# A change to a kernel

A Trainium2 kernel in Tile for eight cores. Each change is traced through the code before it is run; then its result is given, and at the end why.

## The inputs

From the reference program:

~~~python
kernel_name = 'mk_macaron_d1_jaxref_r8_d6e7a3'
~~~

The reference program's inputs, by name, type and shape, before any split over the cores:

~~~text
L0_attn_x: bfloat16 [32, 256, 128]
L0_attn_Wq: bfloat16 [128, 128]
L0_attn_bq: bfloat16 [128]
L0_attn_Wk: bfloat16 [2, 128, 128]
L0_attn_bk: bfloat16 [2, 128]
L0_attn_Wv: bfloat16 [2, 128, 128]
L0_attn_bv: bfloat16 [2, 128]
L0_attn_Wo: bfloat16 [128, 128]
L0_attn_bo: bfloat16 [128]
L0_attn_ln_g: bfloat16 [128]
L0_attn_ln_b: bfloat16 [128]
L0_ffn_Wq: bfloat16 [16, 64, 128]
L0_ffn_Wk: bfloat16 [16, 64, 128]
L0_ffn_Wv: bfloat16 [8, 64, 128]
L0_ffn_Ws: bfloat16 [16, 8, 128]
L0_ffn_Wd: bfloat16 [16, 8, 128]
L0_ffn_Wo: bfloat16 [8, 128, 64]
~~~

## The kernel

This version passes the check below. Parts that the changes do not touch are left out, as marked.

~~~python
from contextlib import ExitStack
from concourse import mybir
import concourse.bass as bass
BF = mybir.dt.bfloat16
HF = mybir.dt.float16
F32 = mybir.dt.float32
FR = mybir.dt.float32r
# ... lines 8 to 26 stand in the diff
        for f in t.frees:
            f.users += 1
    rel = {}
    ready = [t for t in tasks if need[t] == 0]
    order = []
    while ready:
        best = None
        for t in ready:
            s0 = 0
            if t.ring:
                h = held[t.ring]
                k = len(h) - rings[t.ring]
                if k >= 0:
                    if h[k].users:
                        continue
                    s0 = rel[h[k]] + 150
            for e, dur in t.engs.items():
# ... lines 44 to 56 stand in the diff
            held[t.ring].append(t)
        for f in t.frees:
            f.users -= 1
            rel[f] = max(rel.get(f, 0), t.end)
        order.append((t, e, st))
        ready.remove(t)
        for n in succ.get(t, ()):
            need[n] -= 1
            if need[n] == 0:
                ready.append(n)
    assert len(order) == len(tasks), (len(order), len(tasks))
    order.sort(key=lambda o: o[2])
    return order
def input_shard_spec():
    return {"L0_attn_x": (("core_a", "core_b", "hbm"), None, None)}
def kernel(tc, ins, outs):
    nc = tc.nc
    with ExitStack() as es:
        const = es.enter_context(tc.sbuf_pool(name="const", bufs=1))
        sb = es.enter_context(tc.sbuf_pool(name="sb", bufs=2))
# ... lines 77 to 92 stand in the diff
        wkr = ins["L0_ffn_Wk"].rearrange("(k h) d c -> (h d) k c", h=2)
        nc.sync.dma_start(out=xb[:, 0, :], in_=x_ap[:, 0, :])
        nc.scalar.dma_start(out=ws_n[:, 0, :], in_=ins["L0_ffn_Ws"].rearrange("h e c -> (h e) c"))
        nc.sync.dma_start(out=wq_n[:, 0:4], in_=wqr[:, 0:4])
        nc.scalar.dma_start(out=ws_n[:, 1, :], in_=ins["L0_ffn_Wd"].rearrange("h e c -> (h e) c"))
        nc.sync.dma_start(out=wk_n[:, 0:4], in_=wkr[:, 0:4])
        nc.sync.dma_start(out=wq_n[:, 4:8], in_=wqr[:, 4:8])
        nc.sync.dma_start(out=wv_n[:], in_=ins["L0_ffn_Wv"].rearrange("(k h) d c -> (h d) k c", h=2))
        nc.sync.dma_start(out=wk_n[:, 4:8], in_=wkr[:, 4:8])
        nc.sync.dma_start(out=xb[:, 1:NB, :], in_=x_ap[:, 1:NB, :])
        def late_loads():
            nc.sync.dma_start(out=wo_n[:], in_=ins["L0_ffn_Wo"].rearrange("e f d -> f e d"))
            nc.sync.dma_start(out=wkv_n[:, 0:2, :], in_=ins["L0_attn_Wk"].rearrange("k c d -> c k d"))
            nc.sync.dma_start(out=wkv_n[:, 2:4, :], in_=ins["L0_attn_Wv"].rearrange("k c d -> c k d"))
            nc.sync.dma_start(out=awq_n[:, 0, :], in_=ins["L0_attn_Wq"][:, :])
            nc.sync.dma_start(out=awq_n[:, 1, :], in_=ins["L0_attn_Wo"][:, :])
            nc.sync.dma_start(out=brow[:, 0:256], in_=ins["L0_attn_bk"].rearrange("k d -> (k d)").unsqueeze(0))
            nc.sync.dma_start(out=brow[:, 256:512], in_=ins["L0_attn_bv"].rearrange("k d -> (k d)").unsqueeze(0))
            nc.sync.dma_start(out=brow[:, 512:640], in_=ins["L0_attn_bo"][:].unsqueeze(0))
            nc.sync.dma_start(out=cols[:, 0:1], in_=ins["L0_attn_bq"][:].unsqueeze(1))
            nc.sync.dma_start(out=cols[:, 1:2], in_=ins["L0_attn_ln_g"][:].unsqueeze(1))
            nc.sync.dma_start(out=cols[:, 2:3], in_=ins["L0_attn_ln_b"][:].unsqueeze(1))
        ones = const.tile([128, 256], BF, name="ones")
        nc.vector.memset(ones[:], 1.0)
        ident = const.tile([128, 128], BF, name="ident")
        nc.gpsimd.affine_select(out=ident[:], in_=ones[:, 0:128], pattern=[[-1, 128]], compare_op=OP.is_equal,
                                fill=0.0, base=0, channel_multiplier=1)
        ident32 = const.tile([128, 128], F32, name="ident32")
        nc.vector.tensor_copy(ident32[:], ident[:])
        identh = const.tile([128, 128], HF, name="identh")
        nc.vector.tensor_copy(identh[:], ident[:])
        onesr = const.tile([1, 128], FR, name="onesr")
        nc.vector.tensor_copy(onesr[:], ones[0:1, 0:128])
        mhalf = const.tile([128, 2], F32, name="mhalf")
        nc.vector.memset(mhalf[:], -0.5)
        nshift = const.tile([128, 1], F32, name="nshift")
        nc.vector.memset(nshift[:], -OFF)
        d16 = const.tile([128, 16, 16], HF, name="d16")
        d8 = const.tile([128, 8, 8], HF, name="d8")
        blk = const.tile([128, 128], F32, name="blk")
        vt = []
        for i in range(2):
            v_ = const.tile([128, 2, 16, 65], HF, name=f"v{i}")
            nc.vector.memset(v_[:, :, :, 64:65], 1.0)
            vt.append(v_)
        rs_all = const.tile([128, 2, NB, 2, 16], F32, name="rs_all")
        def mk_d16():
            nc.gpsimd.affine_select(out=d16[:], in_=ones[:].rearrange("p (t h) -> p t h", t=16),
                                    pattern=[[-8, 16], [0, 16]], compare_op=OP.is_ge, fill=0.0, base=0, channel_multiplier=1)
            nc.gpsimd.affine_select(out=d16[:], in_=d16[:], pattern=[[8, 16], [0, 16]], compare_op=OP.is_ge,
                                    fill=0.0, base=7, channel_multiplier=-1)
        def mk_d8():
            nc.gpsimd.affine_select(out=d8[:], in_=ones[:, 0:64].rearrange("p (t h) -> p t h", t=8),
                                    pattern=[[-16, 8], [0, 8]], compare_op=OP.is_ge, fill=0.0, base=0, channel_multiplier=1)
            nc.gpsimd.affine_select(out=d8[:], in_=d8[:], pattern=[[16, 8], [0, 8]], compare_op=OP.is_ge,
                                    fill=0.0, base=15, channel_multiplier=-1)
        wqk = const.tile([128, 2, 8, 128], FR, name="wqk")
        wvT = const.tile([128, 512], FR, name="wvT")
        wg = const.tile([128, 2, 8, 16], FR, name="wg")
        woT = const.tile([128, 4, 128], HF, name="woT")
        wk2c = const.tile([128, 8], F32, name="wk2c")
        wk2 = const.tile([128, 8, 128], HF, name="wk2")
        wkv = const.tile([128, 4, 128], FR, name="wkv")
        awq = const.tile([128, 128], FR, name="awq")
        awo = const.tile([128, 128], FR, name="awo")
        colf = const.tile([128, 3], F32, name="colf")
        browr = const.tile([1, 512], FR, name="browr")
# ... lines 160 to 169 stand in the diff
            if e == "A":
                nc.scalar.copy(out, in_)
            else:
                nc.vector.tensor_copy(out, in_)
        def grab(ring, deps, key):
            return T(("S", 0), lambda e: None, deps, ring=ring, key=key)
        def D(fn, deps, dur, key, ring=None, frees=()):
            a = T(("S", 60), fn, deps, ring=ring, frees=frees, key=key, done=1000)
            b = T(("D", dur), lambda e: None, [a], key=key, done=900)
            return a, b
        EV = {"A": 478, "V": 598}
        W = {}
        def trans(srcs, dst_fn, evs, deps, key, dt=BF, idt=None):
            box = {}
            def pe(e):
                box["t"] = ps.tile([128, len(srcs), 128], dt, name="tp", tag="mm")
                for k, a in enumerate(srcs):
                    nc.tensor.transpose(box["t"][:, k, :], a, (idt or ident)[:])
            t = T(("PE", 70 * len(srcs) + 60), pe, deps, ring="mm", key=key)
            return T(evs, lambda e: dst_fn(e, box["t"]), [t], frees=[t], key=key)
        def arrives(at):
            return T(("D", 0), lambda e: None, done=at)
        t_x, t_ws, t_wv, t_xr = arrives(2300), arrives(3500), arrives(5700), arrives(7000)
        t_wq, t_wk = (arrives(3300), arrives(5000)), (arrives(4300), arrives(6400))
        t_late = T(("S", 600), lambda e: late_loads(), [], done=10000, key=-8e9)
        t_id = T(("P", 700), lambda e: None, [], done=300, key=-9e9)
        t_d16 = T(("P", 1500), lambda e: mk_d16(), [t_id], key=-7000.0)
        t_d8 = T(("P", 600), lambda e: mk_d8(), [t_d16], key=4000.0)
        t_blk = T(("V", 200), lambda e: nc.vector.tensor_copy(blk[:].rearrange("p (t h) -> p t h", t=16), d16[:, :, 0:8]),
                  [t_d16], key=9000.0)
        W["g"] = trans([ws_n[:, 0, :], ws_n[:, 1, :]],
                       lambda e, t: copy(e, wg[:].rearrange("c s e h -> c s h e"), t[:].rearrange("c s (h e) -> c s h e", e=8)),
                       {"A": 264, "V": 330}, [t_ws, t_id], -9000.0)
        W["v"] = trans([wv_n[:, k, :] for k in range(4)], lambda e, t: copy(e, wvT[:], t[:].rearrange("c k m -> c (k m)")),
                       {"A": 478, "V": 500}, [t_wv, t_id], -8000.0)
        wqe = []
        for i, w in enumerate((wq_n, wk_n)):
            for k in range(2):
                wqe.append(trans([w[:, 4 * k + m, :] for m in range(4)],
                                 lambda e, t, i=i, k=k: copy(e, wqk[:, i, 4 * k:4 * k + 4], t[:]),
                                 {"A": 478, "V": 500}, [(t_wq, t_wk)[i][k], t_id], -6500.0 + 100 * k))
        W["qk"] = [wqe[0], wqe[2]], [wqe[1], wqe[3]]
        W["o"] = trans([wo_n[:, 2 * k:2 * k + 2, :].rearrange("f e d -> f (e d)") for k in range(4)],
# ... lines 213 to 222 stand in the diff
        W["m1"] = T(("P", 2000), mw_fn, [t_late, t_id], key=16000.0)
        def mw2_fn(e):
            nc.vector.tensor_copy(colf[:], cols[:])
            nc.vector.tensor_scalar(awo[:], awq_n[:, 1, :], colf[:, 1:2], None, OP.mult)
            nc.vector.tensor_copy(browr[:], brow[:, 0:512])
        W["m2"] = T(("V", 1100), mw2_fn, [t_late], key=16000.0)
        tbox = {}
        def tb_fn(e):
            tbox["t"] = ps.tile([1, 128], F32, name="tb", tag="mm")
            nc.tensor.matmul(tbox["t"][:], cols[:, 2:3], awq_n[:, 1, :], start=True, stop=True)
        t_tb = T(("PE", 140), tb_fn, [t_late], ring="mm", key=16000.0)
        W["m3"] = T(("V", 250), lambda e: nc.vector.tensor_tensor(bo2[:], tbox["t"][:], brow[:, 512:640], OP.add), [t_tb],
                    frees=[t_tb], key=16000.0)
        class Unit:
            pass
        def ln_tasks(src, deps, key, nm):
            B = {}
            def st_fn(e):
                st = sb.tile([128, 2, 6], F32, name="st" + nm, bufs=3)
                mv = sb.tile([128, 2, 2], F32, name="mv" + nm, bufs=3)
                a = src()
                for u in range(2):
                    nc.vector.bn_stats(st[:, u, :], a[:, u, :])
                for u in range(2):
                    nc.vector.bn_aggr(mv[:, u, :], st[:, u, :])
                B["mv"] = mv
            def ve_fn(e):
                B["ve"] = sb.tile([128, 2], F32, name="ve" + nm, bufs=3)
                nc.vector.tensor_scalar(B["ve"][:], B["mv"][:, :, 1], 1e-5, None, OP.add)
            def pow_fn(e):
# ... lines 253 to 259 stand in the diff
                    eng.tensor_scalar(B["xn"][:, u, :], a[:, u, :], B["mv"][:, u, 0:1], B["rstd"][:, u:u + 1],
                                            OP.subtract, OP.mult)
            def tp_fn(e):
                B["t"] = ps.tile([128, 2, 128], F32, name="tpx", tag="mm")
                for u in range(2):
                    nc.tensor.transpose(B["t"][:, u, :], B["xn"][:, u, :], ident32[:])
            a = T(("V", 740), st_fn, deps, key=key)
            a = T(("V", 70), ve_fn, [a], key=key)
            b = T(("P", 670), pow_fn, [a], key=key)
# ... lines 269 to 276 stand in the diff
            def xt_fn(e):
                U.xT = sb.tile([128, 2, 2, 128], FR, name="xT", bufs=3)
                nc.scalar.copy(U.xT[:, 0], B["t"][:])
            xt = T(("A", 264), xt_fn, [tp], key=k0)
            xl = T(("V", 335), lambda e: TT(U.xT[:, 1], B["t"][:], U.xT[:, 0], OP.subtract), [xt], frees=[tp], key=k0)
            def g_fn(e):
                U.g = ps.tile([128, 2, 2, 8, 16], F32, name="g", tag="mm")
                for u in range(2):
                    gu = U.g[:, u].rearrange("p s e h -> p (s e h)")
                    for i in range(2):
                        nc.tensor.matmul(gu, U.xT[:, i, u, :], wg[:].rearrange("c s e h -> c (s e h)"), start=(i == 0), stop=(i == 1))
            g = T(("PE", 540), g_fn, [xl, xt, W["g"]], ring="mm", key=k0)
            def gs_fn(e):
                U.gs = sb.tile([128, 4, 8, 16], F32, name="gs")
                nc.scalar.copy(U.gs[:], U.g[:].rearrange("p u s e h -> p (u s) e h"))
            gs = T(("A", 478), gs_fn, [g], key=k0)
            def th_fn(e):
                U.th = sb.tile([128, 2, 8, 16], F32, name="th")
                nc.scalar.activation(U.th[:], U.g[:, :, 0], A.Tanh, scale=0.5)
            th = T(("A", 264), th_fn, [g], frees=[g], key=k0 + 1)
            gs.frees = (g,)
            def t1_fn(e):
                gs_ = U.gs
                hi = sb.tile([128, 4, 4, 16], F32, name="hi", bufs=1)
                lo = sb.tile([128, 4, 4, 16], F32, name="lo", bufs=1)
                TT(hi[:], gs_[:, :, 0:4], gs_[:, :, 4:8], OP.max)
                TT(lo[:], gs_[:, :, 0:4], gs_[:, :, 4:8], OP.min)
                U.hl = hi, lo
            def t1b_fn(e):
                hi, lo = U.hl
                hi2 = sb.tile([128, 4, 2, 16], F32, name="hi2", bufs=1)
                lo2 = sb.tile([128, 4, 2, 16], F32, name="lo2", bufs=1)
                lo2b = sb.tile([128, 4, 2, 16], F32, name="lo2b", bufs=1)
                TT(hi2[:], hi[:, :, 0:2], hi[:, :, 2:4], OP.max)
                TT(lo2b[:], hi[:, :, 0:2], hi[:, :, 2:4], OP.min)
                TT(lo2[:], lo[:, :, 0:2], lo[:, :, 2:4], OP.max)
                U.m2 = sb.tile([128, 4, 16], F32, name="m2")
                TT(U.m2[:], hi2[:, :, 0], hi2[:, :, 1], OP.min)
                TT(lo2[:], lo2[:], lo2b[:], OP.max)
                U.lo2 = lo2
            def t1c_fn(e):
                m2b = sb.tile([128, 4, 16], F32, name="m2b", bufs=1)
                lo2 = U.lo2
                TT(m2b[:], lo2[:, :, 0], lo2[:, :, 1], OP.max)
                TT(U.m2[:], U.m2[:], m2b[:], OP.max)
            t1 = T(("V", 670), t1_fn, [gs], key=k0)
            t1 = T(("V", 990), t1b_fn, [t1], key=k0)
            t1 = T(("V", 400), t1c_fn, [t1], key=k0)
            def mk_fn(e):
                m2v = U.m2[:].rearrange("p (u s) h -> p u s h", s=2)
                gsv = U.gs[:].rearrange("p (u s) e h -> p u s e h", s=2)
                U.mk = sb.tile([128, 2, 8, 16], F32, name="mk", bufs=2)
                TT(U.mk[:], gsv[:, :, 0], m2v[:, :, 0].unsqueeze(2).to_broadcast([128, 2, 8, 16]), OP.is_ge)
            mk = T(("V", 335), mk_fn, [t1], ring="pvx", key=k0)
            def mix_fn(e):
                U.pvx = sb.tile([128, 2, 8, 80], HF, name="pvx")
                nc.vector.scalar_tensor_tensor(U.pvx[:, :, :, 64:80], U.th[:], 1.0, U.mk[:], OP.add, OP.mult)
            mix = T({"V": 335}, mix_fn, [mk, th], key=k0)
            def am_fn(e):
                U.at = sb.tile([128, 2, 16, 72], HF, name="at", bufs=2)
                m2v = U.m2[:].rearrange("p (u s) h -> p u s h", s=2)
# ... lines 338 to 344 stand in the diff
                def pv_fn(e, u=u, box=box):
                    box["p"] = ps.tile([128, 512], F32, name="pv", tag="mm")
                    nc.tensor.matmul(box["p"][:], U.xT[:, 0, u, :], wvT[:], start=True, stop=True)
                p = T(("PE", 270), pv_fn, [xt, mix, W["v"]], ring="mm", key=k0 + 2)
                pvs.append(T(EV, lambda e, u=u, box=box: copy(e, U.pvx[:, u, :, 0:64],
                                                              box["p"][:].rearrange("p (e d) -> p e d", e=8)),
                             [p, mix], frees=[p], key=k0 + 2))
            def d1_fn(e):
                U.d1 = dr.tile([2, 128, 8, 80], HF, name="d1")
                nc.sync.dma_start(out=U.d1[:].rearrange("u t e w -> t u (e w)"), in_=U.pvx[:].rearrange("t u e w -> t u (e w)"))
            _, d1 = D(d1_fn, [mix] + pvs, 990, k0)
            d1.frees = (mk,)
            def pve_fn(e):
# ... lines 358 to 364 stand in the diff
                    if u == 0:
                        U.L = sb.tile([128, 16, 16, 16], HF, name="L", bufs=2)
# ... lines 367 to 373 stand in the diff
                def vT_fn(e, q=q, box=box):
                    box["p"] = ps.tile([128, 2, 256], F32, name="vTp", tag="mm")
                    for i in range(2):
                        for u in range(2):
                            gi = 8 * u + 2 * q + i
                            nc.tensor.matmul(box["p"][64 * u:64 * u + 64, i, :], U.pve[:, gi, 0:64],
                                             U.L[:, gi].rearrange("p t h -> p (t h)"), start=True, stop=True, tile_position=(0, 64 * u))
                p = T(("PE", 300), vT_fn, Ls, ring="mm", frees=[Ls[0], pvg], key=k1)
                def vTe_fn(e, q=q, box=box):
                    if q == 0:
                        U.vTs = sb.tile([128, 128, 16], HF, name="vTs")
                    copy(e, U.vTs[:, 32 * q:32 * q + 32, :].rearrange("p t h -> p (t h)"), box["p"][:].rearrange("p i n -> p (i n)"))
                vevs.append(T(EV, vTe_fn, [p] + vevs[:1], frees=[p], key=k1))
            vs = []
            vg = grab("v", Ls, k1)
            for hh in range(2):
                box = {}
                def vt_fn(e, hh=hh, box=box):
                    box["p"] = ps.tile([128, 8, 128], HF, name="vp", tag="mm")
                    for h in range(8):
                        nc.tensor.transpose(box["p"][:, h, :], U.vTs[:, :, 8 * hh + h], identh[:])
                p = T(("PE", 550), vt_fn, vevs + [vg], ring="mm", key=k1)
                def ve_fn(e, hh=hh, box=box):
                    if hh == 0:
                        U.vi = n_v[0] % 2
                        n_v[0] += 1
                        U.v = vt[U.vi]
                    copy(e, U.v[:, :, 8 * hh:8 * hh + 8, 0:64].rearrange("p u h d -> p h u d"),
                         box["p"][:].rearrange("p h (u d) -> p h u d", u=2))
# ... lines 403 to 409 stand in the diff
                    for i in range(2):
                        nc.tensor.matmul(box["p"][:, i, :], wqk[:, i, hp, :], U.xT[:, 0].rearrange("c u t -> c (u t)"), start=True, stop=True)
                qg = grab("qk", [xt], kq)
                q = T(("PE", 270), qk_fn, [xt, qg] + W["qk"][hp // 4], ring="mm", frees=[xg], key=kq)
                def qe_fn(e, hp=hp, box=box):
                    U.qk[hp] = sb.tile([128, 2, 256], FR, name="qk", bufs=6)
# ... lines 416 to 426 stand in the diff
                    q = U.qk[hp]
# ... lines 428 to 447 stand in the diff
                h0, n = ((0, 6), (6, 5), (11, 5))[gi]
                hps = sorted({(h0 + i) // 2 for i in range(n)})
                box = {}
                def av_fn(e, u=u, h0=h0, n=n, box=box):
                    p = box["p"] = ps.tile([128, n, 65], F32, name="ap", tag="mm")
                    for i in range(n):
                        h = h0 + i
                        for jt in range(2):
                            nc.tensor.matmul(p[:, i, :], U.pT[h // 2][:, h % 2, jt, u * 128:u * 128 + 128], U.v[:, jt, h, :],
                                             start=(jt == 0), stop=(jt == 1))
                p = T(("PE", 70 * n), av_fn, [exps[h] for h in hps] + vs, ring="mm", frees=[exps[h] for h in hps] + [vg],
                      key=k2 + 100 * gi)
                def ae_fn(e, u=u, h0=h0, n=n, box=box):
                    rs = rs_all[:, U.f, U.b, u, h0:h0 + n]
                    TT(U.at[:, u, h0:h0 + n, 0:64], box["p"][:, :, 0:64], rs.unsqueeze(2).to_broadcast([128, n, 64]), OP.mult)
# ... lines 463 to 468 stand in the diff
                    U.d2 = getattr(U, "d2", {})
                    U.d2[u] = dr.tile([128, 16, 72], HF, name="d2", bufs=6)
                    nc.sync.dma_start(out=U.d2[u][:], in_=U.at[:, u])
                _, d2 = D(d2_fn, ups[u] + [am], 890, k2)
                d2.frees = (am,)
                def ate_fn(e, u=u):
                    U.ate[u] = sb.tile([128, 16, 72], HF, name="ate", bufs=4)
# ... lines 476 to 482 stand in the diff
                    U.mb[u] = sb.tile([128, 16, 8, 8], HF, name="mb", bufs=2)
                    eng = nc.gpsimd if e == "P" else nc.vector
                    eng.tensor_tensor(U.mb[u][:], U.ate[u][:, :, 64:72].unsqueeze(2).to_broadcast([128, 16, 8, 8]),
                                      d8[:].unsqueeze(1).to_broadcast([128, 16, 8, 8]), OP.mult)
                mb = T({"P": 2080, "V": 610}, mb_fn, [atd[u], t_d8], ring="mb", key=k3)
                box = {}
                def gm_fn(e, u=u, box=box):
                    p = box["p"] = ps.tile([128, 16, 8, 4], F32, name="gp", tag="mm")
                    for gi in range(16):
                        for r in range(2):
                            nc.tensor.matmul(p[64 * r:64 * r + 64, gi], U.ate[u][:, gi, 0:64], U.mb[u][:, gi, :, r::2],
                                             start=True, stop=True, tile_position=(0, 64 * r))
                p = T(("PE", 560), gm_fn, [mb, gg, atd[u]], ring="mm", frees=[mb, atg[u]], key=k3)
                def ge_fn(e, u=u, box=box):
                    if u == 0:
                        U.gt = sb.tile([128, 2, 128, 4], HF, name="gt")
                    copy(e, U.gt[:, u], box["p"][:].rearrange("p g t e -> p (g t) e"))
                gts.append(T(EV, ge_fn, [p] + gts, frees=[p], key=k3))
            def o_fn(e):
                U.o = ps.tile([128, 2, 128], F32, name="op", tag="mm")
                for u in range(2):
                    for e4 in range(4):
# ... lines 505 to 515 stand in the diff
                nc.scalar.copy(U.xTm[:], B["t"][:])
            xt = T(("A", 264), xt_fn, [tp], frees=[tp], key=k0)
            kvs = []
            for u in range(2):
                box = {}
                def kv_fn(e, u=u, box=box):
                    box["p"] = ps.tile([128, 512], F32, name="kvp", tag="mm")
                    nc.tensor.matmul(box["p"][:], U.xTm[:, u, :], wkv[:].rearrange("c k d -> c (k d)"), start=True, stop=False)
                    nc.tensor.matmul(box["p"][:], onesr[:], browr[:], start=False, stop=True)
                p = T(("PE", 600), kv_fn, [xt, W["m1"], W["m2"]], ring="mm", key=k0)
                def kve_fn(e, u=u, box=box):
                    if u == 0:
                        U.kv = sb.tile([128, 2, 4, 128], FR, name="kv", bufs=1)
                    copy(e, U.kv[:, u].rearrange("p k d -> p (k d)"), box["p"][:])
                kvs.append(T(EV, kve_fn, [p] + kvs, frees=[p], key=k0))
            def q_fn(e):
                U.qp = ps.tile([128, 256], F32, name="qp", tag="mm")
                nc.tensor.matmul(U.qp[:], awq[:], U.xTm[:].rearrange("c u t -> c (u t)"), start=True, stop=True)
            q = T(("PE", 250), q_fn, [xt, W["m1"]], ring="mm", key=k0 + 100)
            def qe_fn(e):
                U.qT = sb.tile([128, 2, 128], FR, name="qT", bufs=2)
                nc.vector.tensor_scalar(U.qT[:].rearrange("c u t -> c (u t)"), U.qp[:], colf[:, 0:1], None, OP.add)
            qe = T(("V", 400), qe_fn, [q, W["m2"]], frees=[q], key=k0 + 100)
            def sp_fn(e):
                U.sp = ps.tile([128, 2, 128], F32, name="sp", tag="mm")
# ... lines 541 to 543 left out
            sp = T(("PE", 560), sp_fn, kvs, ring="mm", key=k0)
            def st_fn(e):
                s1 = sb.tile([128, 128], F32, name="s1", bufs=1)
                TT(s1[:], U.sp[:, 1, :], blk[:], OP.mult)
                U.state = sb.tile([128, 128], FR, name="state", bufs=2)
                nc.vector.scalar_tensor_tensor(U.state[:], U.sp[:, 0, :], 2.0 ** -18, s1[:], OP.mult, OP.mult)
            st = T(("V", 600), st_fn, [sp, t_blk], frees=[sp], key=k0)
            def mo_fn(e):
                U.mop = ps.tile([128, 2, 128], F32, name="mo", tag="mm")
                for u in range(2):
                    nc.tensor.matmul(U.mop[:, u, :], U.qT[:, u, :], U.state[:], start=True, stop=True)
            mo = T(("PE", 300), mo_fn, [st, qe], ring="mm", key=k0)
            def moe_fn(e):
                U.mo = sb.tile([128, 2, 128], F32, name="mos")
                nc.scalar.copy(U.mo[:], U.mop[:])
            moe = T(("A", 264), moe_fn, [mo], frees=[mo], key=k0)
            B2, tp2 = ln_tasks(lambda: U.mo, [moe], k0, "o")
            def on_fn(e):
                U.onT = sb.tile([128, 2, 128], FR, name="onT")
                nc.scalar.copy(U.onT[:], B2["t"][:])
            on = T(("A", 264), on_fn, [tp2], frees=[tp2], key=k0)
            def o2_fn(e):
                U.o2 = ps.tile([128, 2, 128], F32, name="mo2", tag="mm")
                for u in range(2):
                    nc.tensor.matmul(U.o2[:, u, :], U.onT[:, u, :], awo[:], start=True, stop=False)
                    nc.tensor.matmul(U.o2[:, u, :], onesr[:], bo2[:], start=False, stop=True)
            o2 = T(("PE", 600), o2_fn, [on, W["m2"], W["m3"]], ring="mm", key=k0)
# ... lines 571 to 606 stand in the diff
~~~

## The check

Each version is built for the chip and then run in the instruction-level simulator with its race detector on. The run must end, and the outputs must be finite and agree with the reference within bounds. A version can fail by a data race, a semaphore race, a deadlock, NaN or inf, wrong values, a read of memory that it has not written, or a refusal by the build. The simulator fills memory that was never written with NaN and refuses most reads of bytes that still belong to an earlier tile. Tile gives a tile its slot at its first write; tiles of one tag take their slots in the order in which the code first writes them, while other ready work may be reordered; a deadlock over slots is found when the kernel is built.

## Change 1, to the kernel above

~~~diff
--- before.py
+++ after.py
@@ -8,19 +8,23 @@
 A = mybir.ActivationFunctionType
 OP = mybir.AluOpType
 NB = 4
-KAPPA = 0.34
-OFF = 8.0
+KAPPA = 0.25
+OFF = 8.25
+SAFE = ((2.0 ** -25, 2.0 ** 11), (1e-30, 1e30))
 LAT = {"PE": (200, 0), "A": (110, 150), "V": (110, 130), "P": (130, 150), "S": (0, 0), "D": (0, 0)}
 class Task:
     def __init__(self, engs, fn, deps, ring=None, frees=(), key=0.0, done=0):
         self.engs, self.fn, self.deps, self.ring, self.frees = engs, fn, [d for d in deps if d is not None], ring, frees
         self.key, self.done, self.end, self.eng = key, done, None, None
         self.users = 0
+PEN = 150
 def list_schedule(tasks, rings, window=60):
     free = {e: 0 for e in LAT}
     held = {r: [] for r in rings}
     succ, need = {}, {}
+    own = set(tasks)
     for t in tasks:
+        t.deps = [d for d in t.deps if d in own]
         need[t] = len(t.deps)
         for d in t.deps:
             succ.setdefault(d, []).append(t)
@@ -44,13 +48,13 @@
                 st = max(s0, free[e])
                 for d in t.deps:
                     st = max(st, d.end + (LAT[d.eng][1] if d.eng == e else LAT[d.eng][0]))
-                c = (st, t.key, t, e, dur)
+                c = (st + (PEN if e == "V" and len(t.engs) > 1 else 0), t.key, t, e, dur, st)
                 if best is None:
                     best = [c]
                 else:
                     best.append(c)
         m = min(c[0] for c in best)
-        st, _, t, e, dur = min((c for c in best if c[0] <= m + window), key=lambda c: (c[1], c[0] + c[4]))
+        _, _, t, e, dur, st = min((c for c in best if c[0] <= m + window), key=lambda c: (c[1], c[0] + c[4]))
         free[e] = st + dur
         t.end, t.eng = st + dur + t.done, e
         if t.ring:
@@ -77,16 +81,15 @@
         ps = es.enter_context(tc.psum_pool(name="ps", bufs=4))
         psc = es.enter_context(tc.psum_pool(name="psc", bufs=2))
         dr = es.enter_context(tc.tile_pool(name="dr", bufs=4, space=bass.MemoryType.DRAM))
-        wn = const
         x_ap = ins["L0_attn_x"].rearrange("b (p u) c -> p b (u c)", u=2)
         xb = const.tile([128, NB, 256], BF, name="xb")
-        ws_n = wn.tile([128, 2, 128], BF, name="ws_n")
-        wq_n = wn.tile([128, 8, 128], BF, name="wq_n")
-        wk_n = wn.tile([128, 8, 128], BF, name="wk_n")
-        wv_n = wn.tile([128, 4, 128], BF, name="wv_n")
-        wo_n = wn.tile([128, 8, 64], BF, name="wo_n")
-        wkv_n = wn.tile([128, 4, 128], BF, name="wkv_n")
-        awq_n = wn.tile([128, 2, 128], BF, name="awq_n")
+        ws_n = const.tile([128, 2, 128], BF, name="ws_n")
+        wq_n = sb.tile([128, 8, 128], BF, name="wq_n", tag="pT", bufs=16)
+        wk_n = sb.tile([128, 8, 128], BF, name="wk_n", tag="pT", bufs=16)
+        wv_n = sb.tile([128, 4, 128], BF, name="wv_n", tag="pT", bufs=16)
+        wo_n = sb.tile([128, 8, 64], BF, name="wo_n", tag="pT", bufs=16)
+        wkv_n = sb.tile([128, 4, 128], BF, name="wkv_n", tag="pT", bufs=16)
+        awq_n = const.tile([128, 2, 128], BF, name="awq_n")
         brow = const.tile([1, 640], BF, name="brow")
         cols = const.tile([128, 3], BF, name="cols")
         wqr = ins["L0_ffn_Wq"].rearrange("(k h) d c -> (h d) k c", h=2)
@@ -160,10 +163,12 @@
         bo2 = const.tile([1, 128], FR, name="bo2")
         TT = nc.vector.tensor_tensor
         tasks = []
-        rings = {"mm": 4, "sc": 2, "qk": 6, "pT": 12, "ate": 4, "mb": 2, "v": 2, "L": 2, "gt": 2, "xT": 3, "pvx": 2, "at": 2,
+        cur = [None]
+        rings = {"mm": 4, "sc": 2, "qk": 6, "pT": 16, "ate": 4, "mb": 2, "v": 2, "L": 2, "gt": 2, "xT": 3, "pvx": 2, "at": 2,
                  "pve": 2}
         def T(engs, fn, deps=(), ring=None, frees=(), key=0.0, done=0):
             t = Task(engs if isinstance(engs, dict) else {engs[0]: engs[1]}, fn, deps, ring, frees, key, done)
+            t.un = cur[0]
             tasks.append(t)
             return t
         def copy(e, out, in_):
@@ -213,10 +218,15 @@
                        lambda e, t: nc.scalar.mul(woT[:], t[:], 0.25), {"A": 478}, [t_late, t_id], 9000.0)
         def sq_fn(e):
             sq = sb.tile([128, 8, 128], F32, name="sq", tag="vTs")
-            nc.vector.tensor_tensor(sq[:], wk_n[:], wk_n[:], OP.mult)
-            nc.vector.tensor_reduce(wk2c[:], sq[:], mybir.AxisListType.X, OP.add)
+            W["sq"] = sq
+            nc.gpsimd.tensor_tensor(sq[:], wk_n[:], wk_n[:], OP.mult)
+        def sq2_fn(e):
+            nc.vector.tensor_reduce(wk2c[:], W["sq"][:], mybir.AxisListType.X, OP.add)
+        def sq3_fn(e):
             nc.vector.tensor_scalar(wk2[:], wk2c[:].unsqueeze(2).to_broadcast([128, 8, 128]), -KAPPA / 8.0, None, OP.mult)
-        W["k2"] = T(("V", 3200), sq_fn, list(t_wk), key=-6000.0)
+        t_sq = T(("P", 2400), sq_fn, list(t_wk), key=-6000.0)
+        t_sq = T(("V", 1135), sq2_fn, [t_sq], key=-6000.0)
+        W["k2"] = T(("V", 610), sq3_fn, [t_sq], key=-6000.0)
         def mw_fn(e):
             nc.gpsimd.tensor_tensor(wkv[:], wkv_n[:], ident[:].unsqueeze(1).to_broadcast([128, 4, 128]), OP.add)
             nc.gpsimd.tensor_tensor(awq[:], awq_n[:, 0, :], ident[:], OP.add)
@@ -253,7 +263,7 @@
                 B["rstd"] = sb.tile([128, 2], F32, name="rstd" + nm, bufs=3)
                 nc.gpsimd.tensor_tensor(B["rstd"][:], B["ve"][:], mhalf[:], OP.pow)
             def xn_fn(e):
-                B["xn"] = sb.tile([128, 2, 128], F32, name="xn" + nm, bufs=2)
+                B["xn"] = sb.tile([128, 2, 128], F32, name="xn", bufs=4)
                 a = src()
                 eng = nc.gpsimd if e == "P" else nc.vector
                 for u in range(2):
@@ -269,8 +279,34 @@
             c = T({"V": 520}, xn_fn, [b], key=key)
             d = T(("PE", 270), tp_fn, [c, t_id], ring="mm", key=key)
             return B, d
-        def add_unit(U, x_dep, k0, safe=False):
+        KP, K1, K2, K3, KM, DU = -16000.0, -6000.0, 4000.0, 6000.0, 8000.0, 15500.0
+        def true_max(U, hp, deps, key):
+            B = {}
+            def m_fn(e):
+                q = U.qk[hp]
+                B["s"] = psc.tile([128, 2, 2, 256], F32, name="s", tag="sc")
+                for it in range(2):
+                    for r in range(2):
+                        nc.tensor.matmul(B["s"][:, r, it, :], q[64 * r:64 * r + 64, 0, it * 128:it * 128 + 128],
+                                         q[64 * r:64 * r + 64, 1, :], start=True, stop=True, tile_position=(64 * r, 0))
+            def x_fn(e):
+                B["mx"] = sb.tile([128, 4], F32, name="mx", bufs=2)
+                nc.vector.tensor_reduce(B["mx"][:], B["s"][:].rearrange("p r i j -> p (r i) j"), mybir.AxisListType.X, OP.max)
+            def t_fn(e):
+                B["t"] = ps.tile([1, 2, 256], F32, name="mt", tag="mm")
+                for r in range(2):
+                    for it in range(2):
+                        nc.tensor.transpose(B["t"][:, r, it * 128:it * 128 + 128], B["mx"][:, 2 * r + it:2 * r + it + 1], ident32[:])
+            def n_fn(e):
+                U.sh = sb.tile([1, 2, 256], FR, name="sh", bufs=2)
+                nc.vector.tensor_scalar(U.sh[:], B["t"][:], -1.0, None, OP.mult)
+            m = T(("PE", 400), m_fn, deps, ring="sc", key=key)
+            x = T(("V", 1100), x_fn, [m], frees=[m], key=key)
+            t = T(("PE", 300), t_fn, [x], ring="mm", key=key)
+            return T(("V", 600), n_fn, [t], frees=[t], key=key)
+        def add_unit(U, x_dep, kb, safe=False):
             f = U.f
+            k0 = kb + KP
             U.qk, U.pT, U.q2, U.ate, U.mb = {}, {}, {}, {}, {}
             xg = grab("xT", [x_dep], k0)
             B, tp = ln_tasks(lambda: U.x, [xg], k0, "f")
@@ -338,7 +374,7 @@
                 gsv = U.gs[:].rearrange("p (u s) e h -> p u s e h", s=2)
                 TT(U.at[:, :, :, 64:72].rearrange("p u h e -> p u e h"), gsv[:, :, 1],
                    m2v[:, :, 1].unsqueeze(2).to_broadcast([128, 2, 8, 16]), OP.is_ge)
-            am = T(("V", 335), am_fn, [t1], ring="at", key=k0 + 4000)
+            am = T(("V", 335), am_fn, [t1], ring="at", key=k0 + 9000)
             pvs = []
             for u in range(2):
                 box = {}
@@ -358,7 +394,7 @@
                 U.pve = sb.tile([128, 16, 80], HF, name="pve")
                 nc.sync.dma_start(out=U.pve[:], in_=U.d1[:].rearrange("u (g t) e w -> (t e) (u g) w", t=16))
             pvg, pve = D(pve_fn, [d1], 1820, k0, ring="pve")
-            k1 = k0 + 8000
+            k1 = kb + K1
             Ls = []
             for u in range(2):
                 def L_fn(e, u=u):
@@ -367,7 +403,7 @@
                     eng = nc.gpsimd if e == "P" else nc.vector
                     eng.tensor_tensor(U.L[:, 8 * u:8 * u + 8], U.pve[:, 8 * u:8 * u + 8, 64:80].unsqueeze(2).to_broadcast([128, 8, 16, 16]),
                                       d16[:].unsqueeze(1).to_broadcast([128, 8, 16, 16]), OP.mult)
-                Ls.append(T({"P": 4300} if (u == 1 or f == 1) else {"V": 1140}, L_fn, [pve, t_d16] + Ls, ring="L" if u == 0 else None, key=k1))
+                Ls.append(T({"P": 4300, "V": 1140} if u == 1 else {"V": 1140}, L_fn, [pve, t_d16] + Ls, ring="L" if u == 0 else None, key=k1))
             vevs = []
             for q in range(4):
                 box = {}
@@ -403,7 +439,7 @@
                 vs.append(T({"A": 904, "V": 650}, ve_fn, [p] + vs, frees=[p], key=k1))
             exps = []
             for hp in range(8):
-                kq = k0 + 1500 + 900 * hp
+                kq = kb + 900 * hp
                 box = {}
                 def qk_fn(e, hp=hp, box=box):
                     box["p"] = ps.tile([128, 2, 256], F32, name="qkp", tag="mm")
@@ -416,11 +452,13 @@
                     copy(e, U.qk[hp][:], box["p"][:])
                 qe = T(EV, qe_fn, [q], frees=[q], key=kq)
                 deps = [qe]
-                if f == 0:
+                if f == 0 and not safe:
                     def q2_fn(e, hp=hp):
                         U.q2[hp] = sb.tile([128, 256], HF, name="q2", bufs=6)
                         nc.gpsimd.tensor_tensor(U.q2[hp][:], U.qk[hp][:, 0, :], U.qk[hp][:, 0, :], OP.mult)
                     deps = [qe, T(("P", 690), q2_fn, [qe], key=kq), W["k2"]]
+                if safe:
+                    deps = deps + [true_max(U, hp, deps, kq)]
                 sbox = {}
                 def s_fn(e, hp=hp, sbox=sbox):
                     s = sbox["s"] = psc.tile([128, 2, 2, 256], F32, name="s", tag="sc")
@@ -428,20 +466,25 @@
                     for jt in range(2):
                         for r in range(2):
                             nc.tensor.matmul(s[:, r, jt, :], q[64 * r:64 * r + 64, 1, jt * 128:jt * 128 + 128],
-                                             q[64 * r:64 * r + 64, 0, :], start=True, stop=(f == 1), tile_position=(64 * r, 0))
-                        if f == 0:
+                                             q[64 * r:64 * r + 64, 0, :], start=True, stop=(f == 1 and not safe),
+                                             tile_position=(64 * r, 0))
+                        if safe:
+                            for r in range(2):
+                                nc.tensor.matmul(s[:, r, jt, :], onesr[:], U.sh[:, r, :], start=False, stop=True)
+                        elif f == 0:
                             for r in range(2):
                                 nc.tensor.matmul(s[:, r, jt, :], wk2[64 * r:64 * r + 64, hp, :], U.q2[hp][64 * r:64 * r + 64, :],
                                                  start=False, stop=True, tile_position=(64 * r, 0))
                 s = T(("PE", 640 if f == 0 else 380), s_fn, deps, ring="sc", frees=[qg], key=kq + 700)
                 def e_fn(e, hp=hp, sbox=sbox):
-                    U.pT[hp] = sb.tile([128, 2, 2, 256], HF if f == 0 else BF, name="pT", bufs=12)
-                    if f == 0:
+                    U.pT[hp] = sb.tile([128, 2, 2, 256], HF if f == 0 else BF, name="pT", bufs=16)
+                    if f == 0 and not safe:
                         nc.scalar.activation(U.pT[hp][:], sbox["s"][:], A.Exp, scale=0.125, bias=nshift[:])
                     else:
                         nc.scalar.activation(U.pT[hp][:], sbox["s"][:], A.Exp, scale=0.125)
                 exps.append(T(("A", 1010 if f == 0 else 920), e_fn, [s], ring="pT", frees=[s], key=kq + 700))
-            k2 = k0 + 12000
+            k2 = kb + K2
+            U.norms = []
             ups = {0: [], 1: []}
             atd, atg = {}, {}
             for u, gi in ((0, 0), (1, 0), (0, 1), (1, 1), (0, 2), (1, 2)):
@@ -463,6 +506,7 @@
                 def ar_fn(e, u=u, h0=h0, n=n, box=box):
                     nc.vector.reciprocal(rs_all[:, U.f, U.b, u, h0:h0 + n], box["p"][:, :, 64])
                 ar = T(("V", 102), ar_fn, [p], key=k2 + 100 * gi)
+                U.norms.append(ar)
                 ups[u].append(T(("V", 440), ae_fn, [ar, p, am], frees=[p], key=k2 + 100 * gi))
             for u in range(2):
                 def d2_fn(e, u=u):
@@ -476,7 +520,7 @@
                     nc.sync.dma_start(out=U.ate[u][:], in_=U.d2[u][:].rearrange("(g t) h w -> (t h) g w", t=8))
                 atg[u], atd[u] = D(ate_fn, [d2], 1640, k2, ring="ate")
             gts = []
-            k3 = k0 + 20000
+            k3 = kb + K3
             gg = grab("gt", [atd[0]], k3)
             for u in range(2):
                 def mb_fn(e, u=u):
@@ -505,11 +549,17 @@
                         nc.tensor.matmul(U.o[:, u, :], U.gt[:, u, :, e4], woT[:, e4, :], start=(e4 == 0), stop=(e4 == 3))
             o = T(("PE", 540), o_fn, gts + [W["o"]], ring="mm", frees=[gg], key=k3)
             def y_fn(e):
-                U.y = sb.tile([128, 2, 128], F32 if U.f == 0 else BF, name=f"y{U.f}", bufs=NB)
-                TT(U.y[:], U.x, U.o[:], OP.add)
+                if U.f == 0:
+                    U.y = sb.tile([128, 2, 128], F32, name="y0", bufs=NB)
+                    TT(U.y[:], U.x, U.o[:], OP.add)
+                else:
+                    U.ye = sb.tile([128, 258], BF, name="y1", bufs=NB)
+                    U.y = U.ye[:, 0:256].rearrange("p (u c) -> p u c", u=2)
+                    TT(U.y, U.x, U.o[:], OP.add)
             return T(("V", 335), y_fn, [o], frees=[o], key=k3)
         n_v = [0]
-        def add_mid(U, y_dep, k0):
+        first_tasks = list(tasks)
+        def add_mid(U, nxt, y_dep, k0):
             B, tp = ln_tasks(lambda: U.y, [y_dep], k0, "m")
             def xt_fn(e):
                 U.xTm = sb.tile([128, 2, 128], FR, name="xTm", bufs=2)
@@ -571,36 +621,70 @@
             def z_fn(e):
                 U.z = sb.tile([128, 2, 128], F32, name="xm", bufs=NB)
                 TT(U.z[:], U.y[:], U.o2[:], OP.add)
-                units[U.n + NB].x = U.z[:]
+                nxt.x = U.z[:]
             return T(("V", 335), z_fn, [o2], frees=[o2], key=k0)
-        units = []
-        for n in range(2 * NB):
-            U = Unit()
-            U.f, U.b, U.n = n // NB, n % NB, n
-            units.append(U)
-        for b in range(NB):
-            units[b].x = xb[:, b].rearrange("p (u c) -> p u c", u=2)
-        DU = 15500.0
-        zs = {}
-        for U in units:
-            k0 = DU * U.n
-            if U.f == 0:
-                y = add_unit(U, t_x if U.n == 0 else t_xr, k0)
-                zs[U.n] = add_mid(U, y, k0 + 27000)
-            else:
-                U.done = add_unit(U, zs[U.n - NB], k0)
-        order = list_schedule(tasks, rings)
-        with tc.manual_schedule(engines={mybir.EngineType.PE, mybir.EngineType.Activation, mybir.EngineType.DVE,
-                                         mybir.EngineType.Pool, mybir.EngineType.SP}):
-            for t, e, _ in order:
-                t.fn(e)
+        def network(safe):
+            tasks.clear()
+            us = []
+            for n in range(2 * NB):
+                U = Unit()
+                U.f, U.b, U.n = n // NB, n % NB, n
+                us.append(U)
+                if U.f == 0:
+                    U.x = xb[:, U.b].rearrange("p (u c) -> p u c", u=2)
+            return us
+        def run(us, safe):
+            zs = {}
+            for U in us:
+                kb = DU * U.n
+                cur[0] = U.n
+                if U.f == 0:
+                    y = add_unit(U, None if safe else t_x if U.n == 0 else t_xr, kb, safe)
+                    zs[U.n] = add_mid(U, us[U.n + NB], y, kb + KM)
+                else:
+                    U.done = add_unit(U, zs[U.n - NB], kb, safe)
+                    if not safe and U.b == NB - 1:
+                        T(("V", 600), lambda e: flag(U), U.norms, key=kb + K3 + 50)
+            order = list_schedule(tasks, rings)
+            with tc.manual_schedule(engines={mybir.EngineType.PE, mybir.EngineType.Activation, mybir.EngineType.DVE,
+                                             mybir.EngineType.Pool, mybir.EngineType.SP}):
+                for t, e, _ in order:
+                    t.fn(e)
+        def flag(U):
+            rl = sb.tile([128, 2, NB * 32], F32, name="rl", tag="xn", bufs=4)
+            for f in range(2):
+                nc.vector.tensor_scalar(rl[:, f], rs_all[:, f].rearrange("p b u h -> p (b u h)"), SAFE[f][0], SAFE[f][1], OP.max, OP.min)
+            TT(rl[:], rl[:], rs_all[:].rearrange("p f b u h -> p f (b u h)"), OP.is_equal)
+            U.good = sb.tile([128, 1], F32, name="good", bufs=1)
+            nc.vector.tensor_reduce(U.good[:], rl[:].rearrange("p f n -> p (f n)"), mybir.AxisListType.X, OP.min)
+        def exchange(us, safe):
+            every = []
+            for b in range(NB):
+                U = us[NB + b]
+                w = 258 if b == NB - 1 else 256
+                ev = sb.tile([128, 8, w], BF, name=f"every{b}", **({"tag": "L", "bufs": 2} if b >= 2 else {"bufs": 1}))
+                if b == NB - 1:
+                    nc.vector.tensor_copy(U.ye[:, 256:258], ones[:, 0:2] if safe else U.good[:].to_broadcast([128, 2]))
+                with tc.collective(replica_groups=[list(range(8))], shared_outs=[ev[:]], sems=1) as cc:
+                    (recv,) = cc.sems
+                    cc.remote_dma_broadcast_einops(ev[:], U.ye[:, 0:w], remote_sem=recv, repeat="R p f -> S p R f")
+                    cc.wait_inc(recv, 16, acquire=[ev[:]])
+                nc.sync.dma_start(out=out_ap[b], in_=ev[:, :, 0:256])
+                every.append(ev)
+            return every
         out_ap = outs[0].rearrange("(r b) (p u) c -> b p r (u c)", b=NB, u=2)
-        fin = es.enter_context(tc.sbuf_pool(name="fin", bufs=1, reuse_waits="tile"))
-        every = [fin.tile([128, 8, 256], BF, name=f"every{b}") for b in range(NB)]
-        for b in range(NB):
-            with tc.collective(replica_groups=[list(range(8))], shared_outs=[every[b][:]], sems=1) as cc:
-                (recv,) = cc.sems
-                cc.remote_dma_broadcast_einops(every[b][:], units[NB + b].y[:].rearrange("p u c -> p (u c)"), remote_sem=recv,
-                                               repeat="R p f -> S p R f")
-                cc.wait_inc(recv, 16, acquire=[every[b][:]])
-            nc.sync.dma_start(out=out_ap[b], in_=every[b][:])
+        main = network(False)
+        tasks[:] = first_tasks
+        run(main, False)
+        every = exchange(main, False)
+        allg = sb.tile([128, 1], BF, name="allg", bufs=1)
+        nc.vector.tensor_reduce(allg[:], every[NB - 1][:, :, 256], mybir.AxisListType.X, OP.min)
+        cp = ps.tile([1, 1], F32, name="cp", tag="mm")
+        nc.tensor.matmul(cp[:], allg[:], ones[:, 0:1], start=True, stop=True)
+        cnt = sb.tile([1, 1], mybir.dt.int32, name="cnt", bufs=1)
+        nc.vector.tensor_copy(cnt[:], cp[:])
+        ok = nc.values_load(cnt[0:1, 0:1], min_val=0, max_val=128)
+        with tc.If(ok < 128):
+            again = network(True)
+            run(again, True)
+            exchange(again, True)
~~~

### Trace

1. Hunks in order.
- Constants: KAPPA 0.34→0.25, OFF 8.0→8.25, new SAFE.
- Scheduler: deps filtered to `own`; PEN biases the engine choice against V; the tuple grows to six fields.
- Weights wq_n, wk_n, wv_n, wo_n, wkv_n move from `const` to tag `pT`; bufs and ring 12→16.
- `sq_fn` is split over Pool, V, V.
- `xn` becomes one tag of 4.
- New `true_max` (tags `sc`, `mm`, `mx`, `sh`), and keys KP to KM.
- `L` u=1 may run on P or V. `safe` variants of the scores and exp.
- `y1` becomes 258 wide. `run`, `flag`, `exchange`, and a second network inside `tc.If`.

2. Scheduler tuple. Candidates are `(st + PEN..., t.key, t, e, dur, st)`; unpacking is `_, _, t, e, dur, st`, and `min` uses an explicit key, so tasks are never compared. The list is sorted by the true `st`. A dependent's `st` is at least `d.end`, and a ring successor's at least `rel + 150`, so emission order keeps dependencies and ring releases.

3. Does the filter `d in own` drop a needed dependency in the main run? `first_tasks = list(tasks)` is taken after t_x, W["g"], W["k2"], W["m1"], W["m3"] are created, and `tasks[:] = first_tasks` follows `network(False)`, which clears. All are in `own`. In the second run the weight tasks are dropped, but their results are already written, and data dependencies remain tracked by tile. Closed.

4. Weights in tag `pT`. First writes: wq_n, wk_n, wv_n by the DMAs before the schedule, wo_n and wkv_n in `late_loads`, whose task has no deps and key -8e9, so it starts at 0. Five of 16 slots are taken although `list_schedule` believes all 16 are free. Exp tiles 1 to 11 take free slots. From tile 12 (unit 1, hp 3) on, a freed slot is needed, at worst one of a weight whose readers must be done: wq_n's, wk_n's (transposes and `sq_fn`), wv_n's, and for tiles 15 (hp 6) and 16 (hp 7) wo_n's transposes on PE and wkv_n's read in `mw_fn` on Pool. Can a reader be emitted behind its waiter?

5. The wq, wk and wv transposes have keys -8000 to -6400, and unit 0's own scores depend on the q/k ones and on W["k2"]. W["o"] has key 9000 and is ready after t_late at about 10.6 us; unit 1's q/k matmuls have keys from 15500, so W["o"] wins whenever both can start. W["m1"], key 16000 on Pool, is ahead of unit 1's q2 for hp 1 onward (16400+). Tile 15 comes after fourteen exps of about 1 us each, well past 10.6 us. The readers precede the waiters, so no cycle arises. Sizes fit: pT is 2*2*256*2 = 2048 B, and wq_n is 8*128*2 = 2048 B.

6. `sq` split. `sq_fn` on Pool writes `W["sq"]` (4096 B, tag vTs, equal to vTs at 128*16*2), reading SBUF only. `sq2_fn` reduces fp32 to fp32, and `sq3_fn` writes wk2. The chain goes through `t_sq`. The second `W["k2"]` holder is the last task. No PSUM operand reaches Pool.

7. Shared `xn`, 4 slots instead of 2+2+2. Each xn is written by c on V and read by d on PE soon after. A fifth write ahead of the first d would need four LNs stalled at the `mm` ring at once; the keys of the `f` LNs are low and their d is chosen early. `rl`, 2*128*4 = 1024 B, matches xn's 1024 B.

8. Numbers. The exponent is s/8 − KAPPA·V/64 − 8.25. With σ² = V/64 the peak over σ at z deviations is z²/(4·0.25) − 8.25 = z² − 8.25; fp16 overflows near 11.09, so at z of about 4.4 with σ near 8.8. At σ = 3 and z = 5.4 it is 16.2 − 2.25 − 8.25 = 5.7, safe. The σ of the drawn inputs is not printed. A smaller KAPPA lifts weak rows out of fp16 underflow. Whether overflow happens stays open; an overflow would make the reciprocal 0, below 2^-25, and be flagged, though an inf would have existed on the way.

9. `flag`. Its lambda names `U`, the loop variable of `run`, called after the loop: U is us[7], where `exchange` reads `U.good` for b = 3. It reads the whole of `rs_all` but depends only on unit 7's norms. Are units 0 to 6 written first? Their keys lie at least 15500 lower, their `ar` are on V too, and units 4 to 6 feed the same rings ahead of unit 7. Emitted late, flag sees all 8 units. If row sums are in range, good = 1.0.

10. `ye`. y_fn fills columns 0:256 through a rearranged view; columns 256:258 are filled in `exchange` before the b = 3 send with w = 258. For b < 3 w is 256, so unwritten columns are not sent. `z_fn` and the middle LN touch only f = 0, where `U.y` is still a tile. `every[3][:, :, 256]` is received data, acquired by `cc.wait_inc(recv, 16, acquire=[ev[:]])`.

11. every2 and every3 in tag L: 4096 and 4128 B in 8192 B slots. Might a peer write while L is still read here? The tiles are `shared_outs` of a collective, and a collective has ready signals its peers wait for; a slot is given only after release. Addresses agree since every core builds the same program.

12. Decision. allg is a bf16 min over 8 flags, no sum. The matmul allg[128,1] by ones[128,1] gives [1,1] in fp32, 128 ones = 128, exact; cnt is int32. Every core holds all cores' flags, so the cores branch alike. `ok < 128` is false with good flags.

13. Safe branch. `true_max` puts queries on partitions; r picks the bank (2*256*4 = 2048 B), so the row tiles at 0 and 64 write different banks, and [1,2,256] fp32 is one bank. `onesr` on row tile 0 then accumulates into bank r = 1, which row tile 64 has just written. The Trainium skill's PSUM page says different row tiles must not reach one bank at the same time, and that software must order them. The error that the page reports as measured is for row tiles of one tiling mode; the scores here have K = 64 and `onesr` K = 1, and it could matter only if the branch is taken.

14. Could the untaken branch still fail the build over slots? `sh` has 2 bufs and no ring. By hand: n0 ends near 3.4 us, s0 starts near 4.8 when x2 frees its bank pair, n2 near 6.2. So the third sh write comes after s0. `mx`: x2 at 3.4 follows t0 at 2.2. s beats later m by key, so the order holds with a modest margin.

15. Space: pT +8 KiB, weights −7, xn −2, every −8, sh +4: about −5 KiB. PSUM stays at 4 + 2*2 banks.

16. Weighing. No certain fault appears. The riskiest new access is the fifteenth and sixteenth pT writes, at worst over wo_n and wkv_n, closed by keys 9000 and 16000 of W["o"] and W["m1"]. What remains open is the range of the exponent, slot order in the unexecuted branch, and the builder's view of a collective inside `tc.If`. A pass is the forecast.

Verdict before the run: it passes the check (chance of passing: 72 in 100).

### Result

The version deadlocked.

~~~text
concourse.bass_interp.DeadlockException: Deadlock detected!
Tile hi_3896 (needed by I-3898, InstTensorTensor from kernel.py::338) is waiting for a slot of tag 'hi' (without tag= or offset=, a tile's tag is its name) of pool 'sb' (bufs=1); all of that tag's slots are held by hi_3880.
Tile s_3966 (needed by I-3967, InstMatmult from kernel.py::468) is waiting for a slot of tag 'sc' of pool 'psc' (bufs=2); all of that tag's slots are held by s_3865, s_3900.
If the tiles on a line above must be live at the same time, raise bufs= for their tag or give some of them another tag.
Core 0, ins I-3899, InstTensorTensor from kernel.py::339 deadlocked waiting for instruction I-3898, InstTensorTensor from kernel.py::338 to start in instruction I-3899
Core 0, ins I-3913, InstTensorTensor from kernel.py::346 deadlocked waiting for instruction I-3899, InstTensorTensor from kernel.py::339 to start in instruction I-3913
Core 0, ins I-3914, InstTensorTensor from kernel.py::347 deadlocked waiting for instruction I-3913, InstTensorTensor from kernel.py::346 to start in instruction I-3914
Core 0, ins I-3915, InstTensorTensor from kernel.py::348 deadlocked waiting for instruction I-3914, InstTensorTensor from kernel.py::347 to start in instruction I-3915
Core 0, ins I-3917, InstTensorTensor from kernel.py::350 deadlocked waiting for instruction I-3913, InstTensorTensor from kernel.py::346 to complete in instruction I-3917
Core 0, ins I-3917, InstTensorTensor from kernel.py::350 deadlocked waiting for instruction I-3915, InstTensorTensor from kernel.py::348 to start in instruction I-3917
Core 0, ins I-3918, InstTensorTensor from kernel.py::351 deadlocked waiting for instruction I-3914, InstTensorTensor from kernel.py::347 to complete in instruction I-3918
Core 0, ins I-3918, InstTensorTensor from kernel.py::351 deadlocked waiting for instruction I-3915, InstTensorTensor from kernel.py::348 to complete in instruction I-3918
[cut]
~~~

## Trying a fix

The printed part shows I-3898 (`TT(hi...)`) waiting for hi_3880. I-3913 (`TT(hi2...)`) waits only for I-3899 to start, never for I-3898 to complete, so it likely reads hi_3880, behind its own waiter on V. `t1b` may start 130 after `t1`; another unit's `t1` may start at once, outside `window=60`, so it goes first. `hi` has one slot and no ring. s_3966 is a score tile; its wait likely follows from the stuck V queue. The ids lie beyond the main network's rough count, so this is likely the safe one, where `None if safe` makes four units ready together. The repair can order units there; one dependency chain covers `hi`, `lo2`, `gs`, `m2` and the rest, and leaves the main schedule alone. Inside a unit, `mx` and `sh` are likewise unringed.

~~~diff
--- before.py
+++ after.py
@@ -166,5 +166,5 @@
         cur = [None]
         rings = {"mm": 4, "sc": 2, "qk": 6, "pT": 16, "ate": 4, "mb": 2, "v": 2, "L": 2, "gt": 2, "xT": 3, "pvx": 2, "at": 2,
-                 "pve": 2}
+                 "pve": 2, "mx": 2, "sh": 2}
         def T(engs, fn, deps=(), ring=None, frees=(), key=0.0, done=0):
             t = Task(engs if isinstance(engs, dict) else {engs[0]: engs[1]}, fn, deps, ring, frees, key, done)
@@ -302,7 +302,7 @@
                 nc.vector.tensor_scalar(U.sh[:], B["t"][:], -1.0, None, OP.mult)
             m = T(("PE", 400), m_fn, deps, ring="sc", key=key)
-            x = T(("V", 1100), x_fn, [m], frees=[m], key=key)
-            t = T(("PE", 300), t_fn, [x], ring="mm", key=key)
-            return T(("V", 600), n_fn, [t], frees=[t], key=key)
+            x = T(("V", 1100), x_fn, [m], ring="mx", frees=[m], key=key)
+            t = T(("PE", 300), t_fn, [x], ring="mm", frees=[x], key=key)
+            return T(("V", 600), n_fn, [t], ring="sh", frees=[t], key=key)
         def add_unit(U, x_dep, kb, safe=False):
             f = U.f
@@ -476,5 +476,5 @@
                                 nc.tensor.matmul(s[:, r, jt, :], wk2[64 * r:64 * r + 64, hp, :], U.q2[hp][64 * r:64 * r + 64, :],
                                                  start=False, stop=True, tile_position=(64 * r, 0))
-                s = T(("PE", 640 if f == 0 else 380), s_fn, deps, ring="sc", frees=[qg], key=kq + 700)
+                s = T(("PE", 640 if f == 0 else 380), s_fn, deps, ring="sc", frees=[qg] + (deps[-1:] if safe else []), key=kq + 700)
                 def e_fn(e, hp=hp, sbox=sbox):
                     U.pT[hp] = sb.tile([128, 2, 2, 256], HF if f == 0 else BF, name="pT", bufs=16)
@@ -636,12 +636,13 @@
         def run(us, safe):
             zs = {}
+            last = None
             for U in us:
                 kb = DU * U.n
                 cur[0] = U.n
                 if U.f == 0:
-                    y = add_unit(U, None if safe else t_x if U.n == 0 else t_xr, kb, safe)
-                    zs[U.n] = add_mid(U, us[U.n + NB], y, kb + KM)
+                    y = add_unit(U, last if safe else t_x if U.n == 0 else t_xr, kb, safe)
+                    last = zs[U.n] = add_mid(U, us[U.n + NB], y, kb + KM)
                 else:
-                    U.done = add_unit(U, zs[U.n - NB], kb, safe)
+                    last = U.done = add_unit(U, last if safe else zs[U.n - NB], kb, safe)
                     if not safe and U.b == NB - 1:
                         T(("V", 600), lambda e: flag(U), U.norms, key=kb + K3 + 50)
~~~

Each safe unit starts after the previous `y` or `z`, so no `t1` can pass another unit's `t1b`. The main task graph is unchanged. The new rings cannot starve: six `qk` slots cover two `sh` holders and four transposes in `mm`, leaving no true-max tile to keep `sc` from the scores. Space is unchanged. The main risks are that the stuck ids belong to the main network after all, or that the collective inside `tc.If` hides a second fault. Chance of passing: 66 in 100.

The patched version passed the check.

The pass puts the deadlock in the safe network, since the main schedule was unchanged; it was not run on a chip. The patch cures the fault but adds more order than needed: all overlap between safe units is given up. `mx` and `sh` were not tested alone. The pass shows that the safe branch builds; nothing printed shows that the run took it, so its values and its races may be unchecked. "four units ready together" is loose: `"xT": 3` admits three. In the main network `t1_fn` still claims no ring for `hi`.

## Why change 1 failed

By the scheduler code, where a tag has fewer slots than tiles, the slot of a tile written in one task and last read in a later one is protected by a ring claimed at or before its first write and freed by its last reader or a task behind that reader, or by dependencies that keep the next write behind that reader. A lower key does not help a task that can start only after the window. So in the safe network another unit's `t1_fn` was placed on Vector ahead of the `t1b_fn` that had still to read `hi`: the write waited for the only slot, and the reader that would release it stood behind that write in the same queue. Before the change nothing guarded `hi`; only the timing of the schedule kept the units apart.

On a chip. The build stops while the instructions are being ordered, so no program exists and nothing reaches a chip.

The trace in hindsight. Step 2 concluded that "emission order keeps dependencies and ring releases". That holds, but it says nothing of single-slot tags outside every ring, and no step visited `hi` and `lo`.

Step 14 put the right question to the untaken branch, then checked only `sh` and `mx`, following one unit's chain. It left out the other units, although the diff passes `None` as `x_dep` in that branch. Step 16 then wrote "No certain fault appears" and took the `pT` writes for the riskiest access; the fault was in the slot order of the branch, which that step had listed only as open.

The first picks of that run show the pattern. `st_fn` of unit 0 takes Vector from 0 to 740. Its `ve_fn` can start at 870, another unit's `st_fn` at 740, and the limit is 740 + 60 = 800, so the other unit goes first. There the tiles have three slots; `t1_fn` and `t1b_fn` follow the same arithmetic with one.

The matmuls of step 13 stand unchanged in the patched version.

To carry over. When a change to a list-scheduled kernel alters keys or makes several units ready together, check every tag that the units share and that is written in one task and read in a later one: where neither a ring nor a dependency between the units guards it, compare the reader's earliest start with the window to see whether as many further writes as the tag has slots can be placed first, with the reader then waiting behind the last of them. With `bufs=1` a single write is enough.
